# A change to a kernel

A Trainium2 kernel in raw Bass. Each change is traced through the code before it is run; then its result is given, and at the end why.

## The inputs

From the reference program:

~~~python
kernel_name = 'mk_prb_d1_jaxref_r8_8cc22e'
~~~

The reference program's inputs, by name, type and shape:

~~~text
L0_attn_x: float32 [32, 256, 128]
L0_attn_Wq: float32 [128, 128]
L0_attn_Wk: float32 [128, 128]
L0_attn_Wv: float32 [128, 256]
L0_attn_Wg: float32 [128, 256]
L0_attn_Wgk: float32 [128, 4]
L0_attn_bgk: float32 [4]
L0_attn_Wo: float32 [256, 128]
L0_attn_gnorm_w: float32 [64]
L0_ffn_gate_w: float32 [128, 8]
L0_ffn_w1: float32 [8, 128, 512]
L0_ffn_b1: float32 [8, 512]
L0_ffn_w2: float32 [8, 512, 128]
L0_ffn_b2: float32 [8, 128]
~~~

## The kernel

This version passes the check below. Parts that the changes do not touch are left out, as marked.

~~~python
from contextlib import ExitStack
import concourse.bass as bass
from concourse import mybir
ALU = mybir.AluOpType
ACT = mybir.ActivationFunctionType
AX = mybir.AxisListType
F32 = mybir.dt.float32
BF16 = mybir.dt.bfloat16
I32 = mybir.dt.int32
F32R = mybir.dt.float32r
P = 128
LN_EPS = 1e-5
# ... lines 13 to 15 left out
def turn(i, j, d, n):
    return i + (j + d) // n, (j + d) % n
def inside(i, j, d, n):
    return not isinstance(i, int) or 0 <= i * 2 + j + d < n
class Chain:
    def __init__(self, eng, sem, per_step):
        self.eng, self.sem, self.per_step = eng, sem, per_step
    def begin(self, step):
        self.base, self.n = step * self.per_step, 0
    def up(self, ins):
        ins.then_inc(self.sem, 1)
        self.n += 1
    def wait(self):
        self.eng.wait_ge(self.sem, self.base + self.n)
    def end(self):
        assert self.n == self.per_step
def build_layer(nc, x, Wq, Wk, Wv, Wg, Wgk, bgk, Wo, gnorm_w, gate_w, w1, b1, w2, b2, out):
    SEQS, SEQ, D = x.shape
    TOKENS = SEQS * SEQ
    TILES = TOKENS // P
    H = Wgk.shape[1]
    DK = Wq.shape[1] // H
    DV = Wv.shape[1] // H
    HV = H * DV
    EXP, _, FF = w1.shape
    FC = FF // P
    NL = EXP + H
    assert D == P and H * DK == P and SEQ == 2 * P and HV == 2 * P and FF == 4 * P
    GT = 4
    GROUPS = TILES // GT
    R = 8
    BLOCKS = TILES + EXP - 1
# ... lines 48 to 54 stand in the diff
    TH = TILES * H
    KC = TE // P
    BAND = (2 * KC - 1) * P
    x_t = x.rearrange("s (k p) d -> p (s k) d", p=P)
    out_rows = out.rearrange("s n d -> (s n) d")
    out_t = out.rearrange("s (k p) d -> p (s k) d", p=P)
    sorted_dram = nc.dram_tensor("sorted_rows", [ROWS * P, XW], F32).ap()
    xt_dram = nc.dram_tensor("xn_transposed", [GROUPS, P, GT * P], F32).ap()
    gc_dram = nc.dram_tensor("decay_rows", [TH, P], F32).ap()
    eq_dram = nc.dram_tensor("decay_exp_rows", [TH, P], F32).ap()
    with ExitStack() as ctx:
        def sb(name, shape, dt=F32):
            return ctx.enter_context(nc.sbuf_tensor(name, shape, dt))
        def ps(name, shape):
            return ctx.enter_context(nc.psum_tensor(name, shape, F32))
        def sem(name):
            return ctx.enter_context(nc.semaphore(name))
        ident = sb("ident", [P, P])
        upto = sb("upto", [P, P])
        onesf = sb("onesf", [P, P])
        before = sb("before", [P, P], BF16)
        onesb = sb("onesb", [P, P], BF16)
        band_i = sb("band_i", [P, BAND], I32)
        band = sb("band", [P, BAND], BF16)
        iota_i = sb("iota_i", [P, P], I32)
        iota_f = sb("iota_f", [P, P])
        ids = sb("ids", [P, TILES], I32)
        rev_i = sb("rev_i", [P, EXP], I32)
# ... lines 83 to 87 left out
        wq_sb = sb("wq_sb", [P, H * DK])
        wk_sb = sb("wk_sb", [P, H * DK])
        wvg_sb = sb("wvg_sb", [P, 2 * HV])
        w_hi = sb("w_hi", [P, 2 * H * DK + 2 * HV], F32R)
        w_lo = sb("w_lo", [P, 2 * H * DK + 2 * HV], F32R)
        wr_sb = sb("wr_sb", [P, NL])
        wo_raw = sb("wo_raw", [P, 2, D])
        wo_sb = sb("wo_sb", [P, 2, D])
        gn_col = sb("gn_col", [P, 1])
        bgk_bc = sb("bgk_bc", [P, H])
# ... lines 98 to 104 stand in the diff
        rstd = sb("rstd", [P, TILES])
        nmr = sb("nmr", [P, TILES])
        xn = [sb(f"xn{q}", [P, GT, D]) for q in range(4)]
        xts = [sb(f"xts{q}", [P, GT * P]) for q in range(2)]
        lmax = sb("lmax", [P, TILES])
        d_all = sb("d_all", [P, TILES, EXP])
        ex = sb("ex", [P, TILES, EXP])
        sumex = sb("sumex", [P, TILES])
        z = sb("z", [P, TILES, H])
# ... lines 114 to 117 left out
        gc = sb("gc", [P, TILES, H])
        gdiff = sb("gdiff", [P, TH])
        e_k = sb("e_k", [P, TILES, H])
        gcT = sb("gcT", [P, 2, P])
        eqT = sb("eqT", [P, 2, P])
        val = sb("val", [P, TILES, EXP])
        vmax = sb("vmax", [P, TILES])
        onehot = sb("onehot", [P, TILES, EXP], BF16)
        count = sb("count", [P, KC], BF16)
        count_bc = sb("count_bc", [P, KC, P], BF16)
        tot_i = sb("tot_i", [P, EXP], I32)
        nb_i = sb("nb_i", [P, EXP], I32)
        cb = [sb(f"cb{q}", [P, 2 * EXP]) for q in range(2)]
        base = sb("base", [P, EXP])
# ... lines 132 to 140 stand in the diff
        be = sb("be", [P, BLOCKS], I32)
        xT = [sb(f"xT{j}", [P, SEQ]) for j in range(2)]
        x_hi = [sb(f"x_hi{j}", [P, SEQ], F32R) for j in range(2)]
        x_lo = [sb(f"x_lo{j}", [P, SEQ], F32R) for j in range(2)]
        gcB = [sb(f"gcB{j}", [P, 2 * H, P]) for j in range(2)]
        E = [sb(f"E{j}", [P, 2, H * P]) for j in range(2)]
        qb = sb("qb", [P, 2, SEQ])
        eqB = [sb(f"eqB{j}", [P, P]) for j in range(2)]
        qe = [sb(f"qe{j}", [P, P]) for j in range(2)]
# ... lines 150 to 154 left out
        S_sb = sb("S_sb", [P, HV])
        pr = sb("pr", [P, 2, H * P])
        sq = sb("sq", [P, 2, HV])
        ms = sb("ms", [P, 2 * H])
        msn = sb("msn", [P, 2 * H])
        rms = sb("rms", [P, 2 * H])
        og = sb("og", [P, 2, HV])
        on = sb("on", [P, 2, HV])
        oT = sb("oT", [P, 4, P])
# ... lines 164 to 169 stand in the diff
        yb = [sb(f"yb{j}", [P, D]) for j in range(2)]
        yw = [sb(f"yw{j}", [P, D]) for j in range(R)]
        psQK = ps("psQK", [P, 512])
        psVG = ps("psVG", [P, 2, 512])
        psKS = ps("psKS", [P, 512])
        psA = ps("psA", [P, 2, 512])
        psO = ps("psO", [P, 512])
        psT = ps("psT", [P, 512])
        ps_logits = psVG[:].rearrange("p a (t n) -> p (a t) n", n=2 * 512 // TILES)
        x_loaded = [sem(f"x_loaded{q}") for q in range(4)]
# ... lines 180 to 190 left out
        xg_loaded = [sem(f"xg_loaded{j}") for j in range(R)]
# ... lines 192 to 198 left out
        xts_ready = sem("xts_ready")
        lg_ready = sem("lg_ready")
        dve_route = sem("dve_route")
        act_route = sem("act_route")
        pe_route = sem("pe_route")
        blank_made = sem("blank_made")
        first_consts = sem("first_consts")
        band_step = sem("band_step")
        first_band = sem("first_band")
# ... lines 208 to 216 stand in the diff
        qk_ready = sem("qk_ready")
        vg_ready = sem("vg_ready")
        a_ready = sem("a_ready")
        k0_ready = sem("k0_ready")
        s_ready = sem("s_ready")
        o_ready = sem("o_ready")
        qe_ready = sem("qe_ready")
        oT_ps_ready = sem("oT_ps_ready")
        wo_ready = sem("wo_ready")
# ... lines 226 to 231 left out
        dve_ms = sem("dve_ms")
        p_ready = sem("p_ready")
        kd_ready = sem("kd_ready")
        og_ready = sem("og_ready")
        dve_on = sem("dve_on")
        s_copied = sem("s_copied")
        gate_ready = sem("gate_ready")
        res_ready = sem("res_ready")
        pool_dec = sem("pool_dec")
# ... lines 241 to 246 stand in the diff
        h_ready = sem("h_ready")
        gelu_done = sem("gelu_done")
        y_ready = sem("y_ready")
        dve_y = sem("dve_y")
        STATS_N = 9
        W_LOADS = 1 + EXP * (1 + FC)
        MS_N, Y_N = 2, 2
        LAST = SEQS - 1
        block = ctx.enter_context(nc.Block())
        @block.sync
        def _(sp):
            def load_x(i, q):
# ... lines 259 to 265 stand in the diff
                sp.dma_start(xt_dram[bass.ds(g, 1), :, :].rearrange("a p n -> p (a n)"), xts[q % 2][:]).then_inc(xt_stored[q % 2], 16)
            def norm_step(i, q):
                if not (isinstance(i, int) and i + 2 >= GROUPS // 4):
                    load_x(i + 2, q)
                if not (isinstance(i, int) and i * 4 + q < 1):
                    store_xt(*turn(i, q, -1, 4))
            for i in range(2):
                for q in range(4):
                    load_x(i, q)
# ... lines 275 to 285 left out
            cleared = sorted_dram.rearrange("(p a n) c -> p a n c", p=P, n=BR)
            def clear(i, q):
                sp.dma_start(cleared[:, bass.ds((i - 1) * 4 + q, 1), :, :].rearrange("p a n c -> p (a n) c"), blank[:]).then_inc(sort_cleared, 16)
            sp.wait_ge(blank_made, 2)
            with sp.Fori(1, GROUPS // 4 - 2) as i:
# ... lines 291 to 293 left out
            def load_xt(i, j):
                sp.dma_start(xT[j][:], xt_dram[bass.ds(i, 1), :, j * SEQ:(j + 1) * SEQ].rearrange("a p n -> p (a n)")).then_inc(xT_loaded[j], 16)
# ... lines 296 to 314 left out
            def load_gc(i, j):
                s = i * 2 + j
                sp.dma_start(gcB[j][:].rearrange("p h t -> p (h t)"),
                             gc_dram[bass.ds(s * 2 * H, 2 * H), :].rearrange("r t -> (r t)").partition_broadcast(P)).then_inc(gcB_loaded[j], 16)
            def load_eq(i, j):
                s = i * 2 + j
                for h in range(H):
                    sp.dma_start(eqB[j][h * DK:(h + 1) * DK, :],
                                 eq_dram[bass.ds((s * 2 + 1) * H + h, 1), :].rearrange("r t -> (r t)").partition_broadcast(DK)).then_inc(eqB_loaded[j], 16)
            def store_res(i, j):
                s = i * 2 + j
                sp.wait_ge(res_ready, s + 1)
                sp.dma_start(out_t[:, bass.ds(s * 2, 2), :], res[j][:]).then_inc(res_stored[j], 16)
# ... lines 328 to 332 left out
            def step(i, j):
                s = i * 2 + j
                if inside(i, j, 2, SEQS):
                    sp.wait_ge(lo_ready, s + 1)
                    load_xt(i + 1, j)
                    sp.wait_ge(qe_ready, s + 1)
                    load_eq(i + 1, j)
                if inside(i, j, -3, SEQS):
                    store_res(*turn(i, j, -3, 2))
                if inside(i, j, 2, SEQS):
                    sp.wait_ge(e_ready, s + 1)
                    load_gc(i + 1, j)
            for s in range(4):
# ... lines 346 to 349 left out
                step(s // 2, s % 2)
            with sp.Fori(2, 2 + EXP // 2) as i:
                for j in range(2):
                    step(i, j)
                    e = bass.ds((i - 2) * 2 + j, 1)
                    sp.dma_start(w1b[:, e, 0:FF], w1[e, :, :].rearrange("e d f -> d e f")).then_inc(w_loaded, 16)
                    for c in range(FC):
                        sp.dma_start(w2_sb[:, e, c, :], w2[e, c * P:(c + 1) * P, :].rearrange("e f d -> f e d")).then_inc(w_loaded, 16)
            with sp.Fori(2 + EXP // 2, SEQS // 2 - 1) as i:
                for j in range(2):
                    step(i, j)
            for s in range(SEQS - 2, SEQS + 1):
                step(s // 2, s % 2)
            def load_block(i, j):
                b = i * R + j
# ... lines 365 to 372 stand in the diff
                store_res(s // 2, s % 2)
            with sp.Fori(1, TURNS - 1) as i:
                for j in range(R):
                    load_block(i, j)
            for j in range(TAIL):
                load_block(TURNS - 1, j)
            for j in range(2):
                sp.wait_ge(res_stored[j], SEQS // 2 * 16)
        @block.gpsimd
        def _(pool):
# ... lines 383 to 387 left out
            nc.gpsimd.memset(ident[:], 1.0).then_inc(first_consts, 1)
            pool.wait_ge(first_consts, 2)
            nc.gpsimd.affine_select(out=ident[:], in_=ident[:], pattern=[[1, P]], compare_op=ALU.is_equal,
# ... lines 391 to 396 left out
            def rstd_step(i, q):
                g = i * 4 + q
                pool.wait_ge(dve_stats, (g + 1) * STATS_N)
                nc.gpsimd.tensor_tensor(rstd[:, bass.ds(g * GT, GT)], vpe[q][:], neg_half[:, 0:GT], ALU.pow).then_inc(rstd_ready, 1)
# ... lines 401 to 412 left out
            const(nc.gpsimd.iota(ids[:], pattern=[[P, TILES]], base=0, channel_multiplier=1))
# ... lines 414 to 423 left out
            nc.gpsimd.memset(blank[:, :, D + 1:D + 2], float(TOKENS)).then_inc(blank_made, 1)
# ... lines 425 to 428 left out
            with pool.Fori(1, GROUPS // 4) as i:
                for q in range(4):
                    rstd_step(i, q)
            def dec_diff(i, j):
                s = i * 2 + j
                pool.wait_ge(gcB_loaded[j], (i + 1) * 16)
                nc.gpsimd.tensor_tensor(gcB[j][:], gcB[j][:],
                                        gc[:, bass.ds(s * 2, 2), :].rearrange("p k h -> p (k h)").unsqueeze(2).to_broadcast([P, 2 * H, P]),
                                        ALU.subtract).then_inc(pool_dec, 1)
            def dec_mask(i, j):
                s = i * 2 + j
                pool.wait_ge(pool_dec, s * 2 + 1)
                pool.sem_inc(tick, 1)
                nc.gpsimd.affine_select(out=gcB[j][:], in_=gcB[j][:], pattern=[[0, 2 * H], [1, P]], compare_op=ALU.is_ge,
                                        fill=MASKED, base=0, channel_multiplier=-1).then_inc(pool_dec, 1)
            def dec(i, j):
                dec_diff(i, j)
                dec_mask(i, j)
            def rms_step(i, j):
# ... lines 448 to 483 stand in the diff
                pool.wait_ge(sidx_ready, b + 1)
                pool.sem_inc(tick, 1)
                nc.gpsimd.indirect_dma_start(out=out_rows, out_offset=bass.IndirectOffsetOnAxis(ap=sidx[j][:], axis=0),
                                             in_=yw[j][:], in_offset=None, bounds_check=TOKENS - 1, oob_is_err=False,
                                             compute_op=ALU.add).then_inc(scattered[j], 16)
            for j in range(2):
                pool.wait_ge(res_stored[j], SEQS // 2 * 16)
            for j in range(R):
                scatter(0, j)
            with pool.Fori(1, TURNS - 1) as i:
# ... lines 494 to 500 left out
        def _(pe):
            def transposes(i, q):
# ... lines 503 to 506 left out
                for k in range(GT):
                    last = nc.tensor.transpose(psA[:, q % 2, k * P:(k + 1) * P], xn[q][:, k, :], ident[:])
                last.then_inc(xt_ps_ready, 1)
            def logits(i, q):
                g = i * 4 + q
                pe.wait_ge(xts_ready, g + 1)
                for k in range(GT):
                    last = nc.tensor.matmul(ps_logits[:, bass.ds(g * GT + k, 1), 0:NL].rearrange("p a n -> p (a n)"), xts[q % 2][:, k * P:(k + 1) * P], wr_sb[:], start=True, stop=True)
# ... lines 515 to 522 left out
            with pe.Fori(1, GROUPS // 4) as i:
                for q in range(4):
                    logits(*turn(i, q, -2, 4))
# ... lines 526 to 529 left out
            nc.tensor.transpose(psO[:, 2 * P:2 * P + EXP * FC], b1_rows[:], ident[0:EXP * FC, 0:EXP * FC]).then_inc(pe_route, 1)
# ... lines 531 to 539 left out
            for a in range(KC):
                last = nc.tensor.matmul(psT[:, a:a + 1], oh[:, a * P:(a + 1) * P], onesb[:, 0:1], start=True, stop=True)
# ... lines 542 to 546 left out
            for a in range(KC):
                last = nc.tensor.matmul(psT[:, KC:KC + EXP], count_bc[:, a, :], band[:, BAND - EXP:BAND], start=(a == 0), stop=(a == KC - 1))
# ... lines 549 to 572 left out
            def scores(i, j):
                s = i * 2 + j
                pe.wait_ge(qk_copied, s + 1)
                nc.tensor.transpose(psKS[:, 0:P], kT[:, 0:P], ident[:]).then_inc(k0_ready, 1)
# ... lines 577 to 608 left out
            def transpose_on(i, j):
                s = i * 2 + j
                pe.wait_ge(dve_on, (s + 1))
                if not (isinstance(i, int) and s == 0):
                    pe.wait_ge(res_ready, s)
                for k in range(2):
                    for a in range(2):
                        last = nc.tensor.transpose(psT[:, (2 * k + a) * P:(2 * k + a + 1) * P], on[:, k, a * P:(a + 1) * P], ident[:])
                last.then_inc(oT_ps_ready, 1)
            def project_out(i, j):
                s = i * 2 + j
                pe.wait_ge(oT_copied, s + 1)
                for k in range(2):
                    for a in range(2):
                        last = nc.tensor.matmul(psT[:, k * D:(k + 1) * D], oT[:, 2 * k + a, :], wo_sb[:, a, :],
                                                start=(a == 0), stop=(a == 1))
                last.then_inc(wo_ready, 1)
            def step(i, j):
                if inside(i, j, 0, SEQS):
                    scores(i, j)
                if inside(i, j, 1, SEQS):
                    proj_qk(*turn(i, j, 1, 2))
                if inside(i, j, 0, SEQS):
                    state(i, j)
                if inside(i, j, -2, SEQS):
                    project_out(*turn(i, j, -2, 2))
                if inside(i, j, 1, SEQS):
                    proj_vg(*turn(i, j, 1, 2))
                if inside(i, j, 0, SEQS):
                    outputs(i, j)
                if inside(i, j, -1, SEQS):
                    transpose_on(*turn(i, j, -1, 2))
            pe.wait_ge(w_split, 6)
            pe.wait_ge(dve_route, ROUTE["gdiff"])
            step(-1, 1)
            pe.wait_ge(dve_route, ROUTE["read"])
            step(0, 0)
            step(0, 1)
            pe.wait_ge(wo_scaled, 2)
            for j in range(2):
                step(1, j)
            with pe.Fori(2, SEQS // 2 - 1) as i:
                for j in range(2):
                    step(i, j)
            last = SEQS // 2 - 1
            for j in range(2):
                step(last, j)
            psXT = [psQK, psKS]
# ... lines 657 to 666 stand in the diff
                pe.wait_ge(w_copied, b + 1)
                if not (isinstance(i, int) and b < 2):
                    pe.wait_ge(gelu_done, b - 1)
                for c in range(FC):
                    last = nc.tensor.matmul(psVG[:, j % 2, c * P:(c + 1) * P], wbuf[j % 4][:, c * P:(c + 1) * P], xgT[j % 2][:],
                                            start=True, stop=True)
                last.then_inc(h_ready, 1)
            def layer2(i, j, e):
                b = i * R + j
# ... lines 676 to 678 left out
                for c in range(FC):
                    last = nc.tensor.matmul(psY[j % 2][:, 0:D], hid[j % 2][:, c, :],
                                            w2_sb[:, bass.ds(e, 1), c, :].rearrange("p a d -> p (a d)"),
                                            start=(c == 0), stop=(c == FC - 1))
                last.then_inc(y_ready, 1)
            def block_step(i, j):
                layer1(i, j)
                if not (isinstance(i, int) and i * R + j == 0):
                    e = pe.value_load(be[0:1, bass.ds(i * R + j - 1, 1)], min_val=0, max_val=EXP - 1)
                if not (isinstance(i, int) and i * R + j + 1 >= BLOCKS):
                    transpose_rows(*turn(i, j, 1, R))
# ... lines 690 to 696 stand in the diff
            block_step(0, 0)
            transpose_on(last, 1)
            block_step(0, 1)
            project_out(last, 1)
            pe.wait_ge(res_ready, SEQS)
            for j in range(2, R):
                block_step(0, j)
            with pe.Fori(1, TURNS - 1) as i:
                for j in range(R):
# ... lines 706 to 708 left out
            layer2(TURNS - 1, TAIL - 1, pe.value_load(be[0:1, BLOCKS - 1:BLOCKS], min_val=0, max_val=EXP - 1))
        @block.scalar
        def _(act):
            act.dma_start(wr_sb[:, 0:EXP], gate_w).then_inc(wr_loaded, 16)
            act.dma_start(wr_sb[:, EXP:NL], Wgk).then_inc(wr_loaded, 16)
            act.wait_ge(first_consts, 2)
            nc.scalar.activation(warm[:], neg_half[:], ACT.Exp)
            def copy_xt(i, q):
                g = i * 4 + q
                act.wait_ge(xt_ps_ready, g + 1)
                if not (isinstance(i, int) and g < 2):
                    s2, t2 = (q % 2, i * 2 + q // 2)
                    act.wait_ge(xt_stored[s2], t2 * 16)
# ... lines 722 to 728 stand in the diff
                act.wait_ge(nmr_ready, g + 1)
                if not (isinstance(i, int) and i == 0):
                    act.wait_ge(xt_ps_ready, g - 3)
                for k in range(GT):
                    last = norm_tile(xn[q][:, k, :], g * GT + k)
                last.then_inc(xn_ready, 1)
            def norm_step(i, q):
                apply_norm(i, q)
                if not (isinstance(i, int) and i * 4 + q < 1):
                    copy_xt(*turn(i, q, -1, 4))
            for q in range(4):
                norm_step(0, q)
            with act.Fori(1, GROUPS // 4) as i:
# ... lines 742 to 760 left out
            def copy_qk(i, j):
# ... lines 762 to 767 left out
                for b in range(2):
                    last = nc.scalar.activation(qb[:, b, :], psQK[:, 0:SEQ], ACT.Identity, scale=qmask[:, b:b + 1])
# ... lines 770 to 791 left out
                if not (isinstance(i, int) and s == 0):
                    act.wait_ge(dve_ms, (s - 1) * MS_N + 1)
                nc.scalar.activation(sq[:].rearrange("p k n -> p (k n)"), psO[:], ACT.Square).then_inc(sq_ready, 1)
            def copy_oT(i, j):
                s = i * 2 + j
                act.wait_ge(oT_ps_ready, s + 1)
                if not (isinstance(i, int) and s == 0):
                    act.wait_ge(wo_ready, s)
                nc.scalar.copy(oT[:].rearrange("p a t -> p (a t)"), psT[:]).then_inc(oT_copied, 1)
# ... lines 801 to 813 stand in the diff
                if inside(i, j, 0, SEQS):
                    exp_dec(i, j)
                if inside(i, j, -2, SEQS):
                    copy_oT(*turn(i, j, -2, 2))
                if inside(i, j, 1, SEQS):
                    copy_qk(*turn(i, j, 1, 2))
# ... lines 820 to 827 stand in the diff
                step(s // 2, s % 2)
            with act.Fori(2, SEQS // 2 - 1) as i:
                for j in range(2):
                    step(i, j)
            for s in range(SEQS - 2, SEQS + 1):
                step(s // 2, s % 2)
            psXT = [psQK, psKS]
            def copy_rows(i, j):
                b = i * R + j
                act.wait_ge(xgT_ps_ready, b + 1)
                if not (isinstance(i, int) and b < 2):
                    act.wait_ge(h_ready, b - 1)
                nc.scalar.copy(xgT[j % 2][:], psXT[j % 2][:, 0:P]).then_inc(xgT_copied, 1)
            def gelu(i, j):
# ... lines 842 to 845 left out
                if isinstance(i, int) and b < 2:
                    act.wait_ge(*[(dve_ms, SEQS * MS_N), (dve_on, SEQS)][b])
# ... lines 848 to 851 left out
            def block_step(i, j):
                if not (isinstance(i, int) and i * R + j + 1 >= BLOCKS):
                    copy_rows(*turn(i, j, 1, R))
# ... lines 855 to 860 left out
            with act.Fori(1, TURNS - 1) as i:
                for j in range(R):
                    block_step(i, j)
            for j in range(TAIL):
                block_step(TURNS - 1, j)
        @block.vector
        def _(dve):
            c_stats = Chain(dve, dve_stats, STATS_N)
            def statistics(i, q):
                g = i * 4 + q
# ... lines 871 to 877 stand in the diff
                    c_stats.up(nc.vector.bn_aggr(mv[q][:, k, :], stats[q][:, k, :]))
                c_stats.wait()
                c_stats.up(nc.vector.tensor_scalar(vpe[q][:], mv[q][:, :, 1], LN_EPS, None, ALU.add))
                c_stats.end()
            def mean_term(i, q):
                g = i * 4 + q
                dve.wait_ge(rstd_ready, g + 1)
                at = bass.ds(g * GT, GT)
                nc.vector.scalar_tensor_tensor(nmr[:, at], mv[q][:, :, 0], -1.0, rstd[:, at], ALU.mult, ALU.mult).then_inc(nmr_ready, 1)
            def norm_step(i, q):
                if not (isinstance(i, int) and i * 4 + q + 1 >= GROUPS):
                    statistics(*turn(i, q, 1, 4))
# ... lines 890 to 898 left out
            with dve.Fori(1, GROUPS // 4 - 1) as i:
# ... lines 900 to 908 left out
            c = Chain(dve, dve_route, 0)
            c.begin(0)
            def then(ins, name=None):
                c.up(ins)
# ... lines 913 to 918 left out
            def decay_logits(t):
                n = TILES // 2
                zt, f = z[:, t:t + n, :], slice(t * H, (t + n) * H)
                then(nc.vector.tensor_tensor(zt, ps_logits[:, t:t + n, EXP:NL], bc(bgk_bc[:].unsqueeze(1), [P, n, H]), ALU.add))
                then(nc.vector.scalar_tensor_tensor(az[:, f], zf[:, f], -1.0, zf[:, f], ALU.mult, ALU.max), "az" if t else None)
            def router_logits(t):
                n = TILES // 2
# ... lines 926 to 928 left out
            def choose(t):
                n = TILES // 2
                v, m = val[:, t:t + n, :], vmax[:, t:t + n]
                then(nc.vector.scalar_tensor_tensor(v, d_all[:, t:t + n, :], 0.0, bc(rev[:].unsqueeze(1), [P, n, EXP]), ALU.is_equal, ALU.mult))
# ... lines 933 to 951 left out
            decay_logits(TILES // 2)
            router_logits(TILES // 2)
            dve.wait_ge(act_route, 2)
            then(nc.vector.scalar_tensor_tensor(g_all[:], zf, 0.0, l1[:], ALU.min, ALU.subtract))
            then(nc.vector.tensor_scalar(g_all[:], g_all[:], 1.0 / GATE_NORM, None, ALU.mult), "g")
            choose(TILES // 2)
# ... lines 958 to 962 left out
            then(nc.vector.tensor_copy(count[:], psT[:, 0:KC]))
            then(nc.vector.tensor_copy(count_bc[:], bc(count[:].unsqueeze(2), [P, KC, P])), "count")
            dve.wait_ge(pe_route, 5)
            then(nc.vector.tensor_scalar(tot_i[:], psT[:, KC:KC + EXP], float(P - 1), None, ALU.add))
            then(nc.vector.tensor_scalar(nb_i[:], tot_i[:], P.bit_length() - 1, None, ALU.arith_shift_right))
            then(nc.vector.tensor_copy(cb[0][:, EXP:], nb_i[:]))
            k, a = 1, 0
            while k < EXP:
                then(nc.vector.tensor_tensor(cb[1 - a][:, EXP:], cb[a][:, EXP:], cb[a][:, EXP - k:2 * EXP - k], ALU.add))
                k, a = 2 * k, 1 - a
            upto_e = cb[a][:, EXP:]
            then(nc.vector.tensor_scalar(base[:], cb[a][:, EXP - 1:2 * EXP - 1], float(P), None, ALU.mult))
            then(nc.vector.tensor_tensor(slot_f[:], psKS[:, 0:TE].rearrange("p (t e) -> p t e", e=EXP),
                                         bc(base[:].unsqueeze(1), [P, TILES, EXP]), ALU.add), "read")
# ... lines 977 to 993 stand in the diff
                    nc.vector.tensor_scalar(wo_sb[:, a, :], wo_raw[:, a, :], gn_col[:, 0:1], 0.5, ALU.mult, ALU.mult).then_inc(wo_scaled, 1)
            def block_experts():
                late(nc.vector.tensor_copy(iota_f[:], iota_i[:]))
                late(nc.vector.tensor_tensor(isge[:], bc(iota_f[:, 0:BLOCKS].unsqueeze(2), [P, BLOCKS, EXP - 1]),
# ... lines 998 to 1009 stand in the diff
                c_ms.begin(s)
                dve.wait_ge(sq_ready, s + 1)
                c_ms.up(nc.vector.tensor_reduce(ms[:], sq[:].rearrange("p k (h d) -> p (k h) d", d=DV), AX.X, ALU.add))
                c_ms.wait()
                if not (isinstance(i, int) and s == 0):
                    dve.wait_ge(rms_ready, s)
                c_ms.up(nc.vector.tensor_scalar(msn[:], ms[:], 1.0 / DV, RMS_EPS, ALU.mult, ALU.add))
                c_ms.end()
            def scale_q(i, j):
# ... lines 1019 to 1023 left out
                nc.vector.scalar_tensor_tensor(qe[j][:], psQK[:, P:SEQ], float(DK) ** -0.5, eqB[j][:], ALU.mult, ALU.mult).then_inc(qe_ready, 1)
            def probs(i, j):
# ... lines 1026 to 1029 left out
                for r in range(2):
                    dve.wait_ge(a_ready, s * 2 + r + 1)
                    nc.vector.tensor_tensor(pr[:, r, :].rearrange("p (k n) -> p k n", k=2), psA[:, r, :].rearrange("p (k n) -> p k n", k=2),
                                            E[j][:, :, r * SEQ:(r + 1) * SEQ], ALU.mult).then_inc(p_ready, 1)
            def decay_k(i, j):
                s = i * 2 + j
                dve.wait_ge(k0_ready, s + 1)
                nc.vector.tensor_tensor(kd[:].rearrange("p (h d) -> p h d", d=DK), psKS[:, 0:P].rearrange("p (h d) -> p h d", d=DK),
                                        bc(e_k[:, bass.ds(s * 2, 1), :].rearrange("p a h -> p (a h)").unsqueeze(2), [P, H, DK]), ALU.mult).then_inc(kd_ready, 1)
            def gated(i, j):
                s = i * 2 + j
                dve.wait_ge(sq_ready, s + 1)
                nc.vector.tensor_tensor(og[:].rearrange("p k n -> p (k n)"), psO[:], gate[j][:].rearrange("p k n -> p (k n)"), ALU.mult).then_inc(og_ready, 1)
            def normed(i, j):
# ... lines 1044 to 1048 left out
                nc.vector.tensor_tensor(on[:].rearrange("p k (h d) -> p (k h) d", d=DV), og[:].rearrange("p k (h d) -> p (k h) d", d=DV),
                                        bc(rms[:].unsqueeze(2), [P, 2 * H, DV]), ALU.mult).then_inc(dve_on, 1)
            def copy_state(i, j):
                s = i * 2 + j
                dve.wait_ge(s_ready, s + 1)
                if not (isinstance(i, int) and s == 0):
                    dve.wait_ge(o_ready, s)
                nc.vector.tensor_tensor(S_sb[:], psKS[:, HV:2 * HV], headmask[:], ALU.mult).then_inc(s_copied, 1)
            def make_gate(i, j):
                s = i * 2 + j
                dve.wait_ge(v_copied, s + 1)
                dve.wait_ge(th_ready, s + 1)
                nc.vector.scalar_tensor_tensor(gate[j][:], th[:], 1.0, psVG[:, :, HV:2 * HV], ALU.add, ALU.mult).then_inc(gate_ready, 1)
            def residual(i, j):
                s = i * 2 + j
# ... lines 1064 to 1077 stand in the diff
                    decay_k(i, j)
                    make_gate(i, j)
                if inside(i, j, -1, SEQS):
                    gated(*turn(i, j, -1, 2))
                if inside(i, j, 0, SEQS):
                    probs(i, j)
                    copy_state(i, j)
                if inside(i, j, -1, SEQS):
                    normed(*turn(i, j, -1, 2))
                if inside(i, j, -2, SEQS):
                    residual(*turn(i, j, -2, 2))
                if inside(i, j, 1, SEQS):
                    scale_q(*turn(i, j, 1, 2))
            scale_q(0, 0)
            decay_k(0, 0)
            make_gate(0, 0)
            probs(0, 0)
# ... lines 1095 to 1101 stand in the diff
            c_late.end()
            for j in range(2):
                step(1, j)
            with dve.Fori(2, SEQS // 2 - 1) as i:
                for j in range(2):
                    step(i, j)
            last = SEQS // 2 - 1
            for j in range(2):
                step(last, j)
            c_y = Chain(dve, dve_y, Y_N)
            psY = [psO, psT]
            def expert_of(i, j):
                return dve.value_load(be[0:1, bass.ds(i * R + j, 1)], min_val=0, max_val=EXP - 1)
            def copy_w(i, j, e):
                b = i * R + j
# ... lines 1117 to 1129 stand in the diff
                c_y.up(nc.vector.tensor_scalar(yw[j][:], yb[j % 2][:], xg[j][:, D:D + 1], None, ALU.mult))
                c_y.end()
            dve.wait_ge(w_loaded, W_LOADS * 16)
            dve.wait_ge(p_ready, SEQS * 2)
            copy_w(0, 0, expert_of(0, 0))
            mean_square(last, 1)
            gated(last, 1)
            copy_w(0, 1, expert_of(0, 1))
            normed(last, 1)
# ... lines 1139 to 1148 stand in the diff
                return e
            for j in range(R):
                e = block_step(0, j, e)
            with dve.Fori(1, TURNS - 1) as i:
                e = expert_of(*turn(i, 0, 3, R))
                for j in range(R):
                    e = block_step(i, j, e)
            e = expert_of(TURNS - 1, 3)
# ... lines 1157 to 1162 stand in the diff
        "L0_attn_gnorm_w", "L0_ffn_gate_w", "L0_ffn_w1", "L0_ffn_b1", "L0_ffn_w2", "L0_ffn_b2"]
def kernel(**inputs):
    import numpy as _np
    import concourse.bacc as _bacc
    from concourse import mybir as _mybir
    from concourse.bass_utils import run_bass_kernel_spmd as _run
    nc = _bacc.Bacc("TRN2", target_bir_lowering=False, num_devices=1)
    arrays, args = {}, []
    for name in _INS:
        a = _np.ascontiguousarray(inputs[name])
# ... lines 1173 to 1179 left out
~~~

## The check

Each version is built for the chip and then run in the instruction-level simulator with its race detector on. The run must end, and the outputs must be finite and agree with the reference within bounds. A version can fail by a data race, a semaphore race, a deadlock, NaN or inf, wrong values, a read of memory that it has not written, or a refusal by the build. The simulator fills memory that was never written with NaN and refuses most reads of bytes that still belong to an earlier tile.

## Change 1, to the kernel above

~~~diff
--- before.py
+++ after.py
@@ -48,7 +48,7 @@
     TURNS = -(-BLOCKS // R)
     TAIL = BLOCKS - (TURNS - 1) * R
     ROWS = TURNS * R
-    XW = D + 2
+    XW = D + 4
     BR = ROWS // (GROUPS - 4)
     WB = FF + FC + D
     TE = TILES * EXP
@@ -98,7 +98,7 @@
         b1_rows = sb("b1_rows", [EXP * FC, P])
         w1b = sb("w1b", [P, EXP, WB])
         w2_sb = sb("w2_sb", [P, EXP, FC, D])
-        x_all = sb("x_all", [P, TILES, D])
+        x_all = sb("x_all", [P, TILES, XW])
         stats = [sb(f"stats{q}", [P, GT, 6]) for q in range(4)]
         mv = [sb(f"mv{q}", [P, GT, 2]) for q in range(4)]
         vpe = [sb(f"vpe{q}", [P, GT]) for q in range(4)]
@@ -132,9 +132,6 @@
         slot_f = sb("slot_f", [P, TILES, EXP])
         pos = sb("pos", [P, TILES])
         pos_i = sb("pos_i", [P, TILES], I32)
-        extra = sb("extra", [P, TILES, 2])
-        rows = [sb(f"rows{j}", [P, 2, XW]) for j in range(2)]
-        pos_s = [sb(f"pos{j}", [P, 2], I32) for j in range(2)]
         blank = sb("blank", [P, BR, XW])
         isge = sb("isge", [P, BLOCKS, EXP - 1])
         be_f = sb("be_f", [P, BLOCKS])
@@ -164,6 +161,7 @@
         res = [sb(f"res{j}", [P, 2, D]) for j in range(2)]
         sidx = [sb(f"sidx{j}", [P, 1], I32) for j in range(R)]
         xg = [sb(f"xg{j}", [P, XW]) for j in range(R)]
+        xgn = [sb(f"xgn{j}", [P, D]) for j in range(2)]
         xgT = [sb(f"xgT{j}", [P, P]) for j in range(2)]
         wbuf = [t[:].rearrange("p k n -> p (k n)")[:, 0:WB] for t in (E[0], E[1], gcB[0], gcB[1])]
         hid = [t[:].rearrange("p k (c n) -> p (k c) n", n=P) for t in (sq, og)]
@@ -208,9 +206,7 @@
         dve_late = sem("dve_late")
         wo_scaled = sem("wo_scaled")
         sort_cleared = sem("sort_cleared")
-        xn_rows_ready = sem("xn_rows_ready")
-        rows_ready = sem("rows_ready")
-        placed = [sem(f"placed{j}") for j in range(2)]
+        placed = sem("placed")
         w_split = sem("w_split")
         hi_ready = sem("hi_ready")
         lo_ready = sem("lo_ready")
@@ -241,6 +237,7 @@
         rms_ready = sem("rms_ready")
         tick = sem("tick")
         sidx_ready = sem("sidx_ready")
+        xgn_ready = sem("xgn_ready")
         xgT_ps_ready = sem("xgT_ps_ready")
         xgT_copied = sem("xgT_copied")
         w_copied = sem("w_copied")
@@ -259,7 +256,7 @@
                 if not (isinstance(i, int) and i == 0):
                     sp.wait_ge(x_loaded[q], i * 16)
                 g = i * 4 + q
-                sp.dma_start(x_all[:, bass.ds(g * GT, GT), :], x_t[:, bass.ds(g * GT, GT), :]).then_inc(x_loaded[q], 16)
+                sp.dma_start(x_all[:, bass.ds(g * GT, GT), 0:D], x_t[:, bass.ds(g * GT, GT), :]).then_inc(x_loaded[q], 16)
             def store_xt(i, q):
                 g = i * 4 + q
                 sp.wait_ge(xts_ready, g + 1)
@@ -365,8 +362,7 @@
                 if not (isinstance(i, int) and i == 0):
                     sp.wait_ge(dve_y, (b - R + 1) * Y_N)
                 sp.dma_start(xg[j][:], sorted_dram[bass.ds(b * P, P), :]).then_inc(xg_loaded[j], 16)
-            for j in range(2):
-                sp.wait_ge(placed[j], SEQS // 2 * 32)
+            sp.wait_ge(placed, TILES * 16)
             for j in range(R):
                 load_block(0, j)
             for s in range(SEQS - 2, SEQS):
@@ -448,36 +444,29 @@
                 s = i * 2 + j
                 pool.wait_ge(dve_ms, (s + 1) * MS_N)
                 nc.gpsimd.tensor_tensor(rms[:], msn[:], neg_half[:, 0:2 * H], ALU.pow).then_inc(rms_ready, 1)
-            def place_rows(i, j):
-                s = i * 2 + j
-                pool.wait_ge(xn_rows_ready, s + 1)
-                pool.wait_ge(rows_ready, (s + 1) * 2)
+            def place_rows(s):
                 pool.sem_inc(tick, 1)
-                for k in range(2):
-                    nc.gpsimd.indirect_dma_start(out=sorted_dram, out_offset=bass.IndirectOffsetOnAxis(ap=pos_s[j][:, k:k + 1], axis=0),
-                                                 in_=rows[j][:, k, :], in_offset=None).then_inc(placed[j], 16)
-            def step(i, j):
-                if inside(i, j, -1, SEQS):
-                    place_rows(*turn(i, j, -1, 2))
-                if inside(i, j, -2, SEQS):
-                    pool.wait_ge(dve_on, (i * 2 + j - 1))
-                if inside(i, j, 1, SEQS):
-                    dec_diff(*turn(i, j, 1, 2))
-                if inside(i, j, -1, SEQS):
-                    rms_step(*turn(i, j, -1, 2))
-                if inside(i, j, 1, SEQS):
-                    dec_mask(*turn(i, j, 1, 2))
+                for t in range(s * 2, s * 2 + 2):
+                    nc.gpsimd.indirect_dma_start(out=sorted_dram, out_offset=bass.IndirectOffsetOnAxis(ap=pos_i[:, t:t + 1], axis=0),
+                                                 in_=x_all[:, t, :], in_offset=None).then_inc(placed, 16)
+            def step(s):
+                n = s - 1
+                if s == 1:
+                    pool.wait_ge(dve_late, LATE)
+                    pool.wait_ge(sort_cleared, ROWS // BR * 16)
+                if 0 <= n < SEQS:
+                    place_rows(n)
+                if s + 1 < SEQS:
+                    dec_diff(*divmod(s + 1, 2))
+                if 0 <= n < SEQS:
+                    if n > 0:
+                        pool.wait_ge(dve_on, n)
+                    rms_step(*divmod(n, 2))
+                if s + 1 < SEQS:
+                    dec_mask(*divmod(s + 1, 2))
             pool.wait_ge(dve_route, ROUTE["gc"])
-            step(-1, 1)
-            step(0, 0)
-            pool.wait_ge(sort_cleared, ROWS // BR * 16)
-            for s in range(1, 4):
-                step(s // 2, s % 2)
-            with pool.Fori(2, SEQS // 2 - 1) as i:
-                for j in range(2):
-                    step(i, j)
-            for s in range(SEQS - 2, SEQS + 1):
-                step(s // 2, s % 2)
+            for s in range(-1, SEQS + 1):
+                step(s)
             def scatter(i, j):
                 b = i * R + j
                 pool.wait_ge(dve_y, (b + 1) * Y_N)
@@ -657,10 +646,10 @@
             psY = [psO, psT]
             def transpose_rows(i, j):
                 b = i * R + j
-                pe.wait_ge(xg_loaded[j], (i + 1) * 16)
+                pe.wait_ge(xgn_ready, b + 1)
                 if not (isinstance(i, int) and b < 2):
                     pe.wait_ge(xgT_copied, b - 1)
-                nc.tensor.transpose(psXT[j % 2][:, 0:P], xg[j][:, 0:D], ident[:]).then_inc(xgT_ps_ready, 1)
+                nc.tensor.transpose(psXT[j % 2][:, 0:P], xgn[j % 2][:], ident[:]).then_inc(xgT_ps_ready, 1)
             def layer1(i, j):
                 b = i * R + j
                 pe.wait_ge(xgT_copied, b + 1)
@@ -690,7 +679,7 @@
                 if not (isinstance(i, int) and i * R + j == 0):
                     layer2(*turn(i, j, -1, R), e)
             project_out(last, 0)
-            pe.wait_ge(dve_late, 8)
+            pe.wait_ge(dve_late, LATE + 4)
             pe.wait_ge(w_loaded, W_LOADS * 16)
             pe.wait_ge(gate_ready, SEQS)
             transpose_rows(0, 0)
@@ -722,7 +711,7 @@
                     act.wait_ge(lg_ready, g - 1)
                 nc.scalar.copy(xts[q % 2][:], psA[:, q % 2, :]).then_inc(xts_ready, 1)
             def norm_tile(to, t):
-                return nc.scalar.activation(to, x_all[:, bass.ds(t, 1), :].rearrange("p a d -> p (a d)"), ACT.Identity,
+                return nc.scalar.activation(to, x_all[:, bass.ds(t, 1), 0:D].rearrange("p a d -> p (a d)"), ACT.Identity,
                                             bias=nmr[:, bass.ds(t, 1)], scale=rstd[:, bass.ds(t, 1)])
             def apply_norm(i, q):
                 g = i * 4 + q
@@ -801,13 +790,6 @@
             def split_hi(i, j):
                 act.wait_ge(xT_loaded[j], (i + 1) * 16)
                 nc.scalar.copy(x_hi[j][:], xT[j][:]).then_inc(hi_ready, 1)
-            def norm_rows(i, j):
-                s = i * 2 + j
-                if not (isinstance(i, int) and s < 2):
-                    act.wait_ge(placed[j], i * 32)
-                for k in range(2):
-                    last = norm_tile(rows[j][:, k, 0:D], s * 2 + k)
-                last.then_inc(xn_rows_ready, 1)
             def step(i, j):
                 if inside(i, j, -1, SEQS):
                     square(*turn(i, j, -1, 2))
@@ -820,8 +802,6 @@
                     copy_v(*turn(i, j, 1, 2))
                 if inside(i, j, 0, SEQS) and inside(i, j, 2, SEQS):
                     split_hi(*turn(i, j, 2, 2))
-                if inside(i, j, 0, SEQS):
-                    norm_rows(i, j)
                 if inside(i, j, 1, SEQS):
                     tanh(*turn(i, j, 1, 2))
             for s in range(-1, 4):
@@ -871,7 +851,7 @@
                 c_stats.begin(g)
                 dve.wait_ge(x_loaded[q], (i + 1) * 16)
                 for k in range(GT):
-                    c_stats.up(nc.vector.bn_stats(stats[q][:, k, :], x_all[:, bass.ds(g * GT + k, 1), :].rearrange("p a d -> p (a d)")))
+                    c_stats.up(nc.vector.bn_stats(stats[q][:, k, :], x_all[:, bass.ds(g * GT + k, 1), 0:D].rearrange("p a d -> p (a d)")))
                 c_stats.wait()
                 dve.sem_inc(tick, 1)
                 for k in range(GT):
@@ -977,17 +957,19 @@
             then(nc.vector.tensor_tensor(slot_f[:], slot_f[:], onehot[:], ALU.mult))
             then(nc.vector.tensor_reduce(pos[:], slot_f[:], AX.X, ALU.add), "all")
             dve.wait_ge(act_route, 6)
-            c_late = Chain(dve, dve_late, 8)
+            c_late = Chain(dve, dve_late, LATE + 4)
             c_late.begin(0)
             def late(ins):
                 c_late.up(ins)
                 c_late.wait()
             def sort_data():
                 late(nc.vector.tensor_copy(pos_i[:], pos[:]))
-                late(nc.vector.tensor_copy(extra[:, :, 1], ids[:]))
+                late(nc.vector.tensor_copy(x_all[:, :, D + 1], ids[:]))
+                late(nc.vector.tensor_copy(x_all[:, :, D + 2], rstd[:]))
+                late(nc.vector.tensor_copy(x_all[:, :, D + 3], nmr[:]))
                 dve.wait_ge(act_route, 7)
                 late(nc.vector.tensor_reduce(sumex[:], ex[:], AX.X, ALU.add))
-                late(nc.vector.reciprocal(extra[:, :, 0], sumex[:]))
+                late(nc.vector.reciprocal(x_all[:, :, D], sumex[:]))
             def scale_wo():
                 dve.wait_ge(proj_loaded, 16 * 5)
                 for a in range(2):
@@ -998,12 +980,6 @@
                                              bc(upto_e[:, 0:EXP - 1].unsqueeze(1), [P, BLOCKS, EXP - 1]), ALU.is_ge))
                 late(nc.vector.tensor_reduce(be_f[:], isge[:], AX.X, ALU.add))
                 late(nc.vector.tensor_copy(be[:], be_f[:]))
-            def add_extra(i, j):
-                s = i * 2 + j
-                if not (isinstance(i, int) and s < 2):
-                    dve.wait_ge(placed[j], i * 32)
-                nc.vector.tensor_copy(pos_s[j][:], pos_i[:, bass.ds(s * 2, 2)]).then_inc(rows_ready, 1)
-                nc.vector.tensor_copy(rows[j][:, :, D:XW], extra[:, bass.ds(s * 2, 2), :]).then_inc(rows_ready, 1)
             c_ms = Chain(dve, dve_ms, MS_N)
             def mean_square(i, j):
                 s = i * 2 + j
@@ -1064,14 +1040,12 @@
                 dve.wait_ge(wo_ready, s + 1)
                 if not (isinstance(i, int) and s < 2):
                     dve.wait_ge(res_stored[j], i * 16)
-                nc.vector.tensor_tensor(res[j][:], psT[:, 0:2 * D].rearrange("p (k d) -> p k d", d=D), x_all[:, bass.ds(s * 2, 2), :],
+                nc.vector.tensor_tensor(res[j][:], psT[:, 0:2 * D].rearrange("p (k d) -> p k d", d=D), x_all[:, bass.ds(s * 2, 2), 0:D],
                                         ALU.add).then_inc(res_ready, 1)
             def step(i, j):
                 s = i * 2 + j
                 if inside(i, j, 1, SEQS) and not (isinstance(i, int) and s < 1):
                     split_lo(*turn(i, j, 1, 2))
-                if inside(i, j, 0, SEQS):
-                    add_extra(i, j)
                 if inside(i, j, -1, SEQS):
                     mean_square(*turn(i, j, -1, 2))
                 if inside(i, j, 0, SEQS):
@@ -1095,7 +1069,6 @@
             copy_state(0, 0)
             scale_q(0, 1)
             sort_data()
-            add_extra(0, 0)
             scale_wo()
             step(0, 1)
             block_experts()
@@ -1117,13 +1090,18 @@
                 if not (isinstance(i, int) and b < 4):
                     dve.wait_ge(gelu_done, b - 3)
                 nc.vector.tensor_copy(wbuf[j % 4], w1b[:, bass.ds(e, 1), :].rearrange("p a n -> p (a n)")).then_inc(w_copied, 1)
+            def norm_rows(i, j):
+                b = i * R + j
+                dve.wait_ge(xg_loaded[j], (i + 1) * 16)
+                if not (isinstance(i, int) and b < 2):
+                    dve.wait_ge(xgT_ps_ready, b - 1)
+                nc.vector.tensor_scalar(xgn[j % 2][:], xg[j][:, 0:D], xg[j][:, D + 2:D + 3], xg[j][:, D + 3:D + 4], ALU.mult, ALU.add).then_inc(xgn_ready, 1)
             def weigh(i, j):
                 b = i * R + j
                 c_y.begin(b)
                 if not (isinstance(i, int) and i == 0):
                     dve.wait_ge(scattered[j], i * 16)
-                dve.wait_ge(xg_loaded[j], (i + 1) * 16)
-                nc.vector.tensor_copy(sidx[j][:], xg[j][:, D + 1:XW]).then_inc(sidx_ready, 1)
+                nc.vector.tensor_copy(sidx[j][:], xg[j][:, D + 1:D + 2]).then_inc(sidx_ready, 1)
                 dve.wait_ge(y_ready, b + 1)
                 c_y.up(nc.vector.tensor_tensor(yb[j % 2][:], psY[j % 2][:, 0:D], wbuf[j % 4][:, FF + FC:WB], ALU.add))
                 c_y.wait()
@@ -1139,10 +1117,14 @@
             residual(last, 0)
             copy_w(0, 2, expert_of(0, 2))
             e = expert_of(0, 3)
+            norm_rows(0, 0)
             residual(last, 1)
+            norm_rows(0, 1)
             def block_step(i, j, e):
                 if not (isinstance(i, int) and i * R + j + 3 >= BLOCKS):
                     copy_w(*turn(i, j, 3, R), e)
+                if not (isinstance(i, int) and i * R + j + 2 >= BLOCKS):
+                    norm_rows(*turn(i, j, 2, R))
                 if j + 1 < R and not (isinstance(i, int) and i * R + j + 4 >= BLOCKS):
                     e = expert_of(*turn(i, j, 4, R))
                 weigh(i, j)
@@ -1157,6 +1139,7 @@
             for j in range(TAIL):
                 e = block_step(TURNS - 1, j, e)
 POOL_CONSTS = 23
+LATE = 6
 SMALL = 4
 ROUTE = {"az": 10, "d": 12, "g": 14, "onehot": 17, "gc": 18, "gdiff": 19, "count": 21, "read": 29, "all": 31}
 _INS = ["L0_attn_x", "L0_attn_Wq", "L0_attn_Wk", "L0_attn_Wv", "L0_attn_Wg", "L0_attn_Wgk", "L0_attn_bgk", "L0_attn_Wo",
~~~

### Trace

1. The hunks in order.
   - `XW` goes from `D + 2` to `D + 4`. This widens `sorted_rows`, `blank` and `xg`.
   - `x_all` becomes `[P, TILES, XW]`.
   - `extra`, `rows` and `pos_s` go. `xgn` (two `[P, D]` buffers) comes.
   - Semaphores `xn_rows_ready` and `rows_ready` go, `placed` becomes one semaphore, and `xgn_ready` is new.
   - SP: `load_x` writes columns `0:D`, and one wait on `placed` is for `TILES * 16`.
   - Pool: `place_rows` scatters `x_all[:, t, :]` through `pos_i`. The steps are unrolled and the `dve_on` wait moves behind `dec_diff`.
   - PE: `transpose_rows` waits on `xgn_ready` and reads `xgn`. The `dve_late` wait is `LATE + 4`.
   - ACT: `norm_tile` reads `0:D`, and `norm_rows` is removed.
   - DVE: `bn_stats` and `residual` read `0:D`. `sort_data` writes columns D to D+3. `add_extra` is removed. A new `norm_rows` is called before the block loop and in `block_step`.
   - `LATE = 6`.

2. Space. The growth is 16 bytes per tile in `x_all`, 1024 bytes for `xgn`, and 8 bytes per row in `blank` and `xg`. `rows` alone returns 2 * 2 * 130 * 4 = 2080 bytes. The net growth is small, so no sum is needed.

3. Does the late chain count agree? `sort_data` issues `pos_i`, ids, rstd, nmr, `sumex` and the reciprocal, which is 6. `block_experts` issues `iota_f`, `isge`, `be_f` and `be`, which is 4. `Chain(dve, dve_late, LATE + 4)` expects 10. `late` waits after each increment and `sort_data` runs first, so `pool.wait_ge(dve_late, LATE)` covers exactly the six writes. Closed.

4. Who writes the wide row before the scatter reads it? Columns `0:D` come from `load_x`, and DVE waited `x_loaded[q]` in `statistics` before any late work. Columns D to D+3 come from `sort_data`. Pool waits `dve_late` at 6 in step 1, before `place_rows(0)`. All four extra columns are written for every tile at once, so `place_rows(1)` and later need no further wait. Later accesses to `x_all` are reads (`residual`), so removing the waits on `placed` in DVE and ACT leaves no buffer reuse uncovered: `rows` and `pos_s`, the buffers they protected, are gone.

5. Blank rows. The printed line sets `D + 1:D + 2` to `TOKENS`. The other memset that `blank_made` counts is left out, so whether it reaches D+2 and D+3 is not visible.

6. Pool steps by hand.
   - s = -1: `dec_diff(0,0)`, `dec_mask(0,0)`.
   - s = 0: sequence 1.
   - s = 1: late wait, `sort_cleared` wait, `place_rows(0)`, `dec_diff(1,0)`, `rms_step(0,0)` with no `dve_on` wait, `dec_mask(1,0)`.
   - s = 5: `place_rows(4)`, `dec_diff(3,0)`, `dve_on >= 4`, `rms_step(2,0)`.
   - s = SEQS: `place_rows(SEQS-1)` and the last rms.

   Does moving the `dve_on` wait expose `rms`? It still stands before `rms_step`, and `dve_on >= n` means the normed reads of sequences 0 to n-1 are done. `dec_diff` has its own `gcB_loaded` wait, and SP loads that buffer only after `e_ready`. Closed.

7. `placed` counts two DMAs per sequence at 16 each, so 2 * SEQS * 16 = `TILES * 16`. The Trainium skill's DMA page warns that an intermediate value on a shared semaphore does not tell which DMA landed. Here only the full total is waited for, so the warning does not bite.

8. The new DVE operation: `tensor_scalar` with `xg[j][:, D + 2:D + 3]` and `xg[j][:, D + 3:D + 4]`. These are two `[P, 1]` fp32 scalars of the same dtype, which the Trainium skill's VectorE page requires. It computes x * rstd + nmr, matching the former ACT `scale` and `bias`. The reuse of `xgn[j % 2]` waits `xgT_ps_ready >= b - 1`, which covers transposes 0 to b-2. The operand is legal and its reuse is guarded.

9. `xg` reuse: `load_block` waits `dve_y` for `weigh(b-R)`. That follows `y_ready`, which follows the transpose, which follows `xgn_ready`, which follows the read of `xg`. Closed. `weigh` lost its own `xg_loaded` wait, but `norm_rows` for the same block ran earlier on DVE with that wait.

10. Can the handover at the end of the attention phase advance? DVE order: `copy_w(0, 0)`, `mean_square(last, 1)`, `gated(last, 1)`, `copy_w(0, 1)`, `normed(last, 1)`, `residual(last, 0)`, `copy_w(0, 2)`, `norm_rows(0, 0)`, `residual(last, 1)`, `norm_rows(0, 1)`.
    PE order: `project_out(last, 0)`, three waits, `transpose_rows(0, 0)`, `block_step(0, 0)`, `transpose_on(last, 1)`, `block_step(0, 1)`, `project_out(last, 1)`.

11. The values, with s = SEQS-2 for `(last, 0)` and SEQS-1 for `(last, 1)`. After `project_out(last, 0)`, `wo_ready` is SEQS-1. `residual(last, 0)` waits `wo_ready >= SEQS-1` and can pass. `norm_rows(0, 0)` raises `xgn_ready` to 1. PE's `transpose_rows(0, 0)` waits `xgn_ready >= 1` and passes.
    PE enters `block_step(0, 0)`. `layer1(0, 0)` waits `xgT_copied >= 1`, which ACT can supply. Next is `transpose_rows(*turn(0, 0, 1, R))`, i.e. b = 1, with `pe.wait_ge(xgn_ready, b + 1)`, i.e. 2.

12. Who gives the second `xgn_ready`? Only `norm_rows(0, 1)` on DVE, queued behind `residual(last, 1)`. That one holds `dve.wait_ge(wo_ready, s + 1)`, i.e. `wo_ready >= SEQS`. `wo_ready` is raised only by `last.then_inc(wo_ready, 1)` in `project_out`, once per sequence. The final one is `project_out(last, 1)`, behind `block_step(0, 0)` and `block_step(0, 1)` on PE.

13. Can either side slip past? Both waits stand in the engines' own instruction streams, so neither engine issues later work. `block_step(0, 0)` skips `transpose_rows` only if 1 >= `BLOCKS`, and `BLOCKS = TILES + EXP - 1` is far larger. The `wo_ready` total before `project_out(last, 1)` cannot be SEQS: the steps reach sequence SEQS-3 through `inside(i, j, -2, SEQS)`, then one more follows. Before the change PE waited here on `xg_loaded[1]`, which comes from an SP load and does not depend on DVE reaching that point. The cycle is real and does not depend on timing.

14. The remaining steady state: DVE `block_step(b)` issues `norm_rows(b+2)`, needing `xgT_ps_ready >= b+1`. PE transposes b+1 inside `block_step(b)` ahead of layer 2 of block b-1. Transpose b needs only `norm_rows(b)`, issued in DVE step b-2, so the loop would run.

15. Weighing: the accesses in steps 3, 4, 6 to 9 close. The blank padding stays unseen. The wait cycle of steps 11 to 13 is met on every schedule: PE waits for `xgn_ready` at 2 while DVE waits for `wo_ready` at SEQS. The forecast is a deadlock at the first expert block.

Verdict before the run: it deadlocks (chance of passing: 3 in 100).

### Result

The version deadlocked.

~~~text
DeadlockException: Deadlock detected!
simulate(): machine quiescent with 8 timeline(s) still parked — deadlock:
  Core 0: DVE waits for PE, PE waits for DVE.
  The program has branches, so an instruction said to be still to come may never run.
  Core 0: DVE is stuck at I-5266 (EventSemaphore, just before kernel.py:1043): wo_ready (Sem168) is 31 and must be >= 32. PE I-2366 (Matmult, kernel.py:612) would add 1, but comes 27 instructions after I-2308, where PE is stuck.
  Core 0: PE is stuck at I-2308 (Matmult, kernel.py:652): xgn_ready (Sem187) is 1 and must be >= 2. DVE I-5269 (TensorScalarPtr, kernel.py:1098) would add 1, but comes 2 instructions after I-5266, where DVE is stuck; 21 more instructions would add to it.
  Core 0: SP is stuck at I-611 (DMACopy, kernel.py:324): res_ready (Sem182) is 31 and must be >= 32. DVE I-5267 (TensorTensor, kernel.py:1043) would add 1, but comes 1 instruction after I-5266, where DVE is stuck.
  Core 0: PL is stuck at I-1398 (EventSemaphore, just before kernel.py:475): res_stored1 (Sem121) is 240 and must be >= 256. SP I-611 (DMACopy, kernel.py:324) would add 16, but SP is stuck at it.
  Core 0: ACT is stuck at I-4126 (TensorCopy, kernel.py:820): xgT_ps_ready (Sem188) is 1 and must be >= 2. PE I-2308 (Matmult, kernel.py:652) would add 1, but PE is stuck at it; 21 more instructions would add to it.
~~~

## Trying a fix

Step 12 found it: DVE's wait for wo_ready 32 precedes PE's xgn_ready 2. PE's block_step(0, 1) also needs xgn_ready 3 before project_out(last, 1), so three norm_rows must precede residual(last, 1). Step 5's unseen columns likely lack fill; the printed memset is widened.

~~~diff
--- before.py
+++ after.py
@@ -418,5 +418,5 @@
             nc.gpsimd.memset(blank[:], 0.0).then_inc(blank_made, 1)
             pool.wait_ge(blank_made, 1)
-            nc.gpsimd.memset(blank[:, :, D + 1:D + 2], float(TOKENS)).then_inc(blank_made, 1)
+            nc.gpsimd.memset(blank[:, :, D + 1:XW], float(TOKENS)).then_inc(blank_made, 1)
             pool.wait_ge(first_band, 1)
             const(nc.gpsimd.affine_select(out=band[:], in_=band[:], pattern=[[1, BAND]], compare_op=ALU.is_ge,
@@ -1118,12 +1118,12 @@
             copy_w(0, 2, expert_of(0, 2))
             e = expert_of(0, 3)
-            norm_rows(0, 0)
+            for j in range(3):
+                norm_rows(0, j)
             residual(last, 1)
-            norm_rows(0, 1)
             def block_step(i, j, e):
                 if not (isinstance(i, int) and i * R + j + 3 >= BLOCKS):
                     copy_w(*turn(i, j, 3, R), e)
-                if not (isinstance(i, int) and i * R + j + 2 >= BLOCKS):
-                    norm_rows(*turn(i, j, 2, R))
+                if not (isinstance(i, int) and i * R + j + 3 >= BLOCKS):
+                    norm_rows(*turn(i, j, 3, R))
                 if j + 1 < R and not (isinstance(i, int) and i * R + j + 4 >= BLOCKS):
                     e = expert_of(*turn(i, j, 4, R))
~~~

PE can reach project_out(last, 1) with xgn_ready at 3. norm_rows(0, 2) needs only transpose 0, already issued. Later, norm_rows(b+3) needs transpose b+1, which precedes the layer2(b-1) that weigh(b-1) awaited, so two xgn buffers suffice and each block is normalised once. Padding gets finite values, and out-of-range indices drop its rows. Left-out lines and a race hidden by the deadlock remain the risk. Chance of passing: 85 in 100.

The patched version passed the check.

The run confirms that the cycle is gone; it was not run on a chip. The patch cures it and keeps the change, but `residual(last, 1)` now stands behind two more normalisations. The forecast's "needs only transpose 0" is incomplete: `norm_rows(0, 2)` also waits for `xg_loaded[2]`. The try's "likely lack fill" is false: the first context line of its own diff is `nc.gpsimd.memset(blank[:], 0.0)`, which fills every column of `blank`. The padding was finite without the wider memset, so only the moved `norm_rows` calls belong to the cure.

## Why change 1 failed

The deciding rule shows in the message: each engine's stream stops at an unmet wait, so an increment queued behind it cannot come. Before the change `transpose_rows` waited on `xg_loaded[j]`, raised by loads that SP issues before the last `store_res` calls, so PE could run ahead of DVE here. The Trainium skill's hang page names an unsatisfiable set of semaphore waits as a cause of hangs; a chip would hang too (not run).

The trace in hindsight. The forecast of the deadlock was right. Steps 11 and 12 decided it, by setting `xgn_ready` at 2 against `wo_ready >= SEQS`.

Step 14 is false in "Transpose b needs only `norm_rows(b)`": from b = 2 on, `transpose_rows` also has `pe.wait_ge(xgT_copied, b - 1)`. The verdict does not rest on it.

Step 2 is false in "The net growth is small". With 64 tiles (`SEQS` is 32 by the message), `x_all` and `xgn` grow by 1024 bytes per partition each and `xg` by 64, while `rows`, `extra` and `pos_s` return 2080, 512 and 16. The 8 bytes for each of the few `BR` rows of `blank` do not make up the 496 bytes left, so the total shrinks; the conclusion that space is no problem stands.

Step 5 left open whether columns D+2 and D+3 of the padding were filled. The zero fill that the patch's context prints settles that they were. Step 6's `e_ready` closing leaves the first `gcB` loads to unprinted lines.

To carry over. When a change replaces a wait on a DMA load with a wait on another engine's instruction, list both engines' program order at the phase handover. Count how many such instructions the consumer needs before it issues the increment that the producer is itself waiting for.
